# A change to a kernel

A Trainium2 kernel in Tile for eight cores. Each change is traced through the code before it is run; then its result is given, and at the end why.

## The inputs

From the reference program:

~~~python
kernel_name = 'mk_seq_preln_d1_jaxref_r8_865fb7'
~~~

The reference program's inputs, by name, type and shape, before any split over the cores:

~~~text
L0_attn_hidden_states: bfloat16 [8, 256, 256]
L0_attn_wq: bfloat16 [2048, 256]
L0_attn_wk: bfloat16 [512, 256]
L0_attn_wv: bfloat16 [512, 256]
L0_attn_wo: bfloat16 [256, 2048]
L0_attn_wq_s: bfloat16 [2048, 256]
L0_attn_wk_s: bfloat16 [512, 256]
L0_attn_wv_s: bfloat16 [512, 256]
L0_attn_wo_s: bfloat16 [256, 2048]
L0_ffn_gate_kernel: bfloat16 [256, 8]
L0_ffn_w0_kernel: bfloat16 [8, 256, 512]
L0_ffn_w1_kernel: bfloat16 [8, 256, 512]
L0_ffn_wo_kernel: bfloat16 [8, 512, 256]
~~~

## The kernel

This version passes the check below.

~~~python
import numpy as np
import ml_dtypes
from concourse import bass, mybir
from concourse.libnrt import PhysicalAddress, get_dma_mask_from_physical, logical_to_physical_core_id
F32 = mybir.dt.float32
BF = mybir.dt.bfloat16
AF = mybir.ActivationFunctionType
ALU = mybir.AluOpType
MESH = ("core_a", "core_b", "hbm")
SLOTS = 64
def input_shard_spec():
    return {"L0_attn_hidden_states": (MESH, None, None)}
def _consts():
    inv = 1.0 / 500000.0 ** (np.arange(0, 64, 2, dtype=np.float64) / 64)
    ang = np.arange(256, dtype=np.float64)[None, :] * inv[:, None]
    cos = np.tile(np.cos(ang), (4, 1))
    sin = np.tile(np.sin(ang), (4, 1))
    mask = np.where(np.arange(128)[:, None] > np.arange(128)[None, :], -1e30, 0.0)
    tri = np.triu(np.ones((128, 128)))
    slot = np.tile(np.arange(1, SLOTS + 1, dtype=np.float64), (128, 1))
    return np.concatenate([cos, cos, -sin, sin, np.eye(128), mask, mask, mask, mask, tri, slot], axis=1).astype(ml_dtypes.bfloat16)
def _address(arm, rank):
    logical = arm.logical - arm.logical % 8 + rank
    return PhysicalAddress.from_phys(logical_to_physical_core_id(logical, arm.node_id_4) % 128, node_id=arm.node_id_4)
def kernel(tc, ins, outs):
    nc = tc.nc
    x_d = ins["L0_attn_hidden_states"]
    out_d = outs[0]
    cst_d = nc.inline_tensor(_consts(), name="rope_ident")
    groups = [list(range(8))]
    from contextlib import ExitStack
    with ExitStack() as ctx:
        cp = ctx.enter_context(tc.sbuf_pool(name="cp", bufs=1))
        wp = ctx.enter_context(tc.sbuf_pool(name="wp", bufs=1))
        sm = ctx.enter_context(tc.sbuf_pool(name="sm", bufs=2))
        x_sb = cp.tile([128, 2, 256], BF, name="x_sb")
        nc.sync.dma_start(out=x_sb[:], in_=x_d[0].rearrange("(q p) c -> p q c", p=128))
        idt = cp.tile([128, 640], BF, name="idt")
        nc.scalar.dma_start(out=idt[:], in_=cst_d[:, 1024:1664])
        ident = idt[:, 0:128]
        cst = cp.tile([128, 1024], BF, name="cst")
        coscos = cst[:, 0:512].rearrange("p (a b) -> p a b", a=2)
        sinsin = cst[:, 512:1024].rearrange("p (a b) -> p a b", a=2)
        nc.scalar.preload_act_table(AF.Exp)
        wk_n = wp.tile([128, 4, 256], BF, name="wk_n")
        wq_n = [wp.tile([128, 4, 256], BF, name=f"wq_n{b}") for b in range(2)]
        wq_v = ins["L0_attn_wq"][:, :].rearrange("(n b p) c -> n p b c", p=128, n=4)
        nc.scalar.dma_start(out=wk_n[:], in_=ins["L0_attn_wk"][:, :].rearrange("(b p) c -> p b c", p=128))
        for b in range(2):
            nc.scalar.dma_start(out=wq_n[b][:], in_=wq_v[b])
        nc.scalar.dma_start(out=cst[:], in_=cst_d[:, 0:1024])
        wq_p = wp.tile([128, 2048], BF, name="wq_p")
        wq_g = ins["L0_attn_wq"][1024:2048, :].rearrange("(i jh d) c -> i d jh c", i=4, d=32)
        for i in range(4):
            nc.sync.dma_start(out=wq_p[32 * i:32 * i + 32, :].rearrange("p (a c) -> p a c", c=256), in_=wq_g[i])
        wqT = wp.tile([128, 2, 1024], BF, name="wqT")
        wqT1 = wp.tile([128, 16, 128], BF, name="wqT1")
        wvT = wp.tile([128, 2, 512], BF, name="wvT")
        woT = wp.tile([128, 16, 256], BF, name="woT")
        nc.sync.dma_start_transpose(out=wvT[:], in_=ins["L0_attn_wv"][:, :])
        nc.sync.dma_start_transpose(out=wqT1[:], in_=wq_p[:])
        nc.sync.dma_start_transpose(out=woT[:], in_=ins["L0_attn_wo"][:, :])
        gk = cp.tile([128, 2, 8], BF, name="gk")
        nc.sync.dma_start(out=gk[:], in_=ins["L0_ffn_gate_kernel"][:, :].rearrange("(k p) e -> p k e", p=128))
        dsp = cp.tile([128, 128 + SLOTS], BF, name="dsp")
        nc.sync.dma_start(out=dsp[:], in_=cst_d[:, 1664:1792 + SLOTS])
        w0, w1, wo = [], [], []
        for e in range(8):
            for lst, nm, k in ((w0, "w0", 2), (w1, "w1", 2), (wo, "wo", 4)):
                t = wp.tile([128, k, 1024 // k], BF, name=f"{nm}_{e}")
                nc.sync.dma_start(out=t[:], in_=ins[f"L0_ffn_{nm}_kernel"][e].rearrange("(k p) m -> p k m", p=128))
                lst.append(t)
        nhalf = cp.tile([128, 1], F32, name="nhalf")
        nc.gpsimd.memset(nhalf[:], -0.5)
        v_sb = cp.tile([128, 2, 8, 65], BF, name="v_sb")
        nc.gpsimd.memset(v_sb[:, :, :, 64:65], 1.0)
        def stats(src, q):
            st = sm.tile([128, 6], F32, name="st", tag="st", bufs=4)
            nc.vector.bn_stats(out=st[:], in_=src[:, q, :])
            return spread_of(st)
        def spread_of(st):
            mv = sm.tile([128, 2], F32, name="mv", tag="mv", bufs=4)
            rs = sm.tile([128, 1], F32, name="rs", tag="rs", bufs=4)
            nc.vector.bn_aggr(out=mv[:], in_=st[:])
            nc.vector.tensor_scalar(out=rs[:], in0=mv[:, 1:2], scalar1=1e-5, scalar2=None, op0=ALU.add)
            nc.gpsimd.tensor_tensor(out=rs[:], in0=rs[:], in1=nhalf[:], op=ALU.pow)
            return mv, rs
        def scale(dst, src, q, mv, rs):
            return nc.vector.tensor_scalar(out=dst[:, q, :], in0=src[:, q, :], scalar1=mv[:, 0:1], scalar2=rs[:, 0:1],
                                           op0=ALU.subtract, op1=ALU.mult)
        xn = cp.tile([128, 2, 256], BF, name="xn")
        for q in range(2):
            xn_ins = scale(xn, x_sb, q, *stats(x_sb, q))
        xnT = cp.tile([128, 2, 256], BF, name="xnT")
        wkT = wp.tile([128, 2, 1024 // 2], BF, name="wkT")
        kR = cp.tile([128, 2, 2, 256], BF, name="kR")
        qR = cp.tile([128, 8, 2, 256], BF, name="qR")
        o_sb = cp.tile([128, 2, 2048], BF, name="o_sb")
        oT = cp.tile([128, 2, 16, 128], BF, name="oT")
        x1 = cp.tile([128, 2, 256], F32, name="x1")
        rl_all = cp.tile([128, 16, 4, 1], F32, name="rl_all")
        ones = cp.tile([128, 1], BF, name="ones")
        nc.vector.memset(ones[:], 1.0)
        with tc.psum_pool(name="psA", bufs=2, reuse_waits="tile") as ps, tc.manual_schedule(engines={mybir.EngineType.PE, mybir.EngineType.Pool}):
            turn = [0]
            def mtile(dt, shape):
                if turn[0] is not None:
                    turn[0] += 1
                    if turn[0] % 2 == 0:
                        return ps.tile(shape, dt, name="ma", tag="a%d" % (turn[0] // 2 % 2), bufs=1)
                return ps.tile(shape, dt, name="m", tag="m", bufs=2)
            def w_transpose(src):
                m = mtile(BF, [128, 2, 512])
                for cc in range(2):
                    for b in range(4):
                        nc.tensor.transpose(m[:, cc, b * 128:(b + 1) * 128], src[:, b, cc * 128:(cc + 1) * 128], ident)
                return m
            def x_transpose():
                m = mtile(BF, [128, 2, 256])
                for q in range(2):
                    for cc in range(2):
                        nc.tensor.transpose(m[:, cc, q * 128:(q + 1) * 128], xn[:, q, cc * 128:(cc + 1) * 128], ident)
                nc.vector.tensor_copy(out=xnT[:], in_=m[:])
            rope_n = [0]
            def rope(m, dst):
                raw = sm.tile([128, 2, 256], BF, name="raw", tag="raw", bufs=4)
                t1 = sm.tile([128, 2, 256], BF, name="t1", tag="t1", bufs=4)
                t2 = sm.tile([128, 2, 256], BF, name="t2", tag="t2", bufs=4)
                nc.scalar.copy(out=raw[:], in_=m[:])
                nc.vector.tensor_tensor(out=t1[:], in0=raw[:], in1=coscos, op=ALU.mult)
                nc.vector.tensor_tensor(out=t2[:], in0=raw[:, ::-1, :], in1=sinsin, op=ALU.mult)
                rope_n[0] += 1
                eng = nc.gpsimd if 4 <= rope_n[0] <= 8 else nc.vector
                eng.tensor_tensor(out=dst, in0=t1[:], in1=t2[:], op=ALU.add)
            def proj(stat):
                m = mtile(F32, [128, 2, 256])
                for h in range(2):
                    for cc in range(2):
                        nc.tensor.matmul(m[:, h, :], lhsT=stat(h, cc), rhs=xnT[:, cc, :],
                                         start=cc == 0, stop=cc == 1)
                return m
            def wk_block():
                m = w_transpose(wk_n)
                for cc in range(2):
                    for G in range(2):
                        nc.scalar.copy(
                            out=wkT[:, cc, G * 256:(G + 1) * 256].rearrange("p (h i d) -> p i h d", h=2, i=4),
                            in_=m[:, cc, G * 256:(G + 1) * 256].rearrange("p (i h d) -> p i h d", i=4, h=2))
            def wq_block(b):
                m = w_transpose(wq_n[b])
                for cc in range(2):
                    dst = wqT[:, cc, :].rearrange("p (jh i d) -> p i jh d", jh=8, i=4)[:, 2 * b:2 * b + 2]
                    src = m[:, cc, :].rearrange("p (i jh d) -> p i jh d", i=2, jh=8)
                    if cc == 0:
                        nc.scalar.copy(out=dst, in_=src)
                    else:
                        nc.vector.tensor_copy(out=dst, in_=src)
            def q_tile(t):
                def stat(h, cc):
                    if t < 4:
                        c0 = t * 256 + h * 128
                        return wqT[:, cc, c0:c0 + 128]
                    return wqT1[:, (t - 4) * 4 + h * 2 + cc, :]
                rope(proj(stat), qR[:, t])
            def k_tile(G):
                rope(proj(lambda h, cc: wkT[:, cc, G * 256 + h * 128:G * 256 + h * 128 + 128]), kR[:, G])
            def v_proj(kt):
                m = mtile(F32, [128, 512])
                for cc in range(2):
                    nc.tensor.matmul(m[:], lhsT=xnT[:, cc, kt * 128:(kt + 1) * 128], rhs=wvT[:, cc, :],
                                     start=cc == 0, stop=cc == 1)
                nc.scalar.copy(out=v_sb[:, kt, :, 0:64], in_=m[:].rearrange("p (g d) -> p g d", g=8))
            def scores(u):
                G, cols = u
                n = len(cols) * 128
                P = sm.tile([128, 4, 512], BF, name="P", tag="P", bufs=3)
                sp = [ps.tile([128, 2, 512], F32, name="s", tag="s", bufs=2) for _ in range(2)]
                c = 0
                while c < len(cols):
                    t, qt, kt = cols[c]
                    w = 2 if cols[c + 1:c + 2] == [(t, qt + 1, kt)] else 1
                    for h in range(2):
                        for i in range(4):
                            r = slice(32 * i, 32 * i + 32)
                            nc.tensor.matmul(sp[i // 2][:, i % 2, c * 128:(c + w) * 128],
                                             lhsT=kR[r, G, h, kt * 128:(kt + 1) * 128],
                                             rhs=qR[r, t, h, qt * 128:(qt + w) * 128],
                                             start=h == 0 and c == 0, stop=False)
                    c += w
                diag = [c for c, (t, qt, kt) in enumerate(cols) if qt == kt]
                runs = [(0, 4)] if len(diag) == 4 else [(c, 1) for c in diag]
                for i in range(4):
                    for c, w in runs:
                        nc.tensor.matmul(sp[i // 2][:, i % 2, c * 128:(c + w) * 128], lhsT=ident,
                                         rhs=idt[:, 128:128 + w * 128], start=False, stop=c == runs[-1][0])
                for pr in range(2):
                    last_exp[0] = nc.scalar.activation(out=P[:, 2 * pr:2 * pr + 2, 0:n], in_=sp[pr][:, :, 0:n],
                                                       func=AF.Exp, scale=0.125)
                return u, P
            def attend(uP):
                (G, cols), P = uP
                for t, qt in sorted({(t, qt) for t, qt, kt in cols}):
                    o = mtile(F32, [128, 4, 65])
                    for i in range(4):
                        for kt in range(qt + 1):
                            c = cols.index((t, qt, kt)) * 128
                            nc.tensor.matmul(o[:, i, :], lhsT=P[:, i, c:c + 128], rhs=v_sb[:, kt, 4 * G + i, :],
                                             start=kt == 0, stop=kt == qt)
                    rl = rl_all[:, t * 2 + qt]
                    nc.vector.reciprocal(out=rl, in_=o[:, :, 64:65])
                    nc.vector.tensor_tensor(out=o_sb[:, qt, :].rearrange("p (g j d) -> p j g d", g=8, j=4)[:, t % 4, 4 * G:4 * G + 4, :],
                                            in0=o[:, :, 0:64], in1=rl.broadcast_to([128, 4, 64]), op=ALU.mult)
            def chunks(G, jp):
                return [(4 * G + i) * 2 + jp for i in range(4)]
            def o_transpose(G, pairs, dve=False):
                m = mtile(BF, [128, 8, 128])
                for x, (jp, qt) in enumerate(pairs):
                    for k, n in enumerate(chunks(G, jp)):
                        nc.tensor.transpose(m[:, x * 4 + k, :], o_sb[:, qt, n * 128:(n + 1) * 128], ident)
                for x, (jp, qt) in enumerate(pairs):
                    dst = oT[:, qt].rearrange("p (g jp) k -> p jp g k", jp=2)[:, jp, 4 * G:4 * G + 4, :]
                    (nc.scalar.copy if x and not dve else nc.vector.tensor_copy)(out=dst, in_=m[:, x * 4:x * 4 + 4])
            proj_out = {}
            def out_proj(qt, n0=0, n1=16):
                if n0 == 0:
                    proj_out[qt] = mtile(F32, [128, 256])
                for n in range(n0, n1):
                    nc.tensor.matmul(proj_out[qt][:], lhsT=oT[:, qt, n, :], rhs=woT[:, n, :], start=n == 0, stop=n == 15)
            def residual(qt):
                nc.vector.tensor_tensor(out=x1[:, qt, :], in0=proj_out[qt][:], in1=x_sb[:, qt, :], op=ALU.add)
            def moments(q):
                st = sm.tile([128, 6], F32, name="st", tag="st", bufs=4)
                nc.vector.bn_stats(out=st[:], in_=x1[:, q, :])
                return st
            def center(q, st):
                mv, rs = spread_of(st)
                nc.vector.tensor_scalar(out=xf[:, q, :], in0=x1[:, q, :], scalar1=mv[:, 0:1], scalar2=None, op0=ALU.subtract)
                return rs
            def high(q, rs):
                nc.vector.tensor_scalar(out=xh[:, q, :], in0=xf[:, q, :], scalar1=rs[:, 0:1], scalar2=None, op0=ALU.mult)
            def low(q, rs):
                nc.vector.scalar_tensor_tensor(out=xl[:, q, :], in0=xf[:, q, :], scalar=rs[:, 0:1], in1=xh[:, q, :],
                                               op0=ALU.mult, op1=ALU.subtract)
            halves = {}
            def x_tr_pe(q, lo=False):
                halves[q, lo] = m = mtile(BF, [128, 2, 128])
                for cc in range(2):
                    nc.tensor.transpose(m[:, cc, :], (xl if lo else xh)[:, q, cc * 128:(cc + 1) * 128], ident)
            def x_tr_out(q, lo=False):
                (nc.scalar.copy if lo else nc.vector.tensor_copy)(out=(xlT if lo else xhT)[:, q], in_=halves[q, lo][:])
            def x_tr(q, lo=False):
                x_tr_pe(q, lo)
                x_tr_out(q, lo)
            def spin(n):
                for k in range(n):
                    nc.tensor.matmul(warm[:, k % 2, :], lhsT=junk[:, 0:128], rhs=junk[:], start=True, stop=True)
            def logits(q):
                m = mtile(F32, [128, 8])
                for n in range(4):
                    nc.tensor.matmul(m[:], lhsT=(xhT, xlT)[n // 2][:, q, n % 2, :], rhs=gk[:, n % 2, :], start=n == 0, stop=n == 3)
                return m
            def top2(m):
                top = sm.tile([128, 8], F32, name="top")
                nc.vector.max(out=top[:], in_=m[:])
                return top
            def select(q, m, top):
                nc.vector.tensor_scalar(out=sel[:, q, :], in0=m[:], scalar1=top[:, 1:2], scalar2=None, op0=ALU.is_ge)
            def keep(m):
                lg = sm.tile([128, 8], F32, name="lg")
                nc.vector.tensor_copy(out=lg[:], in_=m[:])
                return lg
            th = cp.tile([128, 2, 2], F32, name="th")
            def lead(q, top):
                nc.vector.tensor_tensor(out=th[:, q, 0:1], in0=top[:, 0:1], in1=top[:, 1:2], op=ALU.subtract)
                nc.scalar.activation(out=th[:, q, 0:1], in_=th[:, q, 0:1], func=AF.Tanh, scale=0.5)
            def weights(args, gathered=True):
                c1 = sm.tile([128, 2, 8], F32, name="c1")
                for q, lg, top in args:
                    nc.vector.tensor_scalar(out=th[:, q, 1:2], in0=th[:, q, 0:1], scalar1=-0.5, scalar2=0.5, op0=ALU.mult, op1=ALU.add)
                    nc.vector.tensor_scalar(out=c1[:, q, :], in0=lg[:], scalar1=top[:, 0:1], scalar2=th[:, q, 0:1],
                                            op0=ALU.is_equal, op1=ALU.mult)
                for q, lg, top in args:
                    nc.vector.tensor_scalar(out=comb[:, q, :], in0=lg[:], scalar1=top[:, 1:2], scalar2=th[:, q, 1:2],
                                            op0=ALU.is_ge, op1=ALU.mult)
                for q, lg, top in args:
                    nc.vector.tensor_tensor(out=comb[:, q, :], in0=comb[:, q, :], in1=c1[:, q, :], op=ALU.add)
                    if gathered:
                        nc.gpsimd.tensor_tensor(
                            out=Wm[:, q].rearrange("p (a b) k -> p a b k", b=2),
                            in0=Pm[:, q].rearrange("p (a b) k -> p a b k", b=2),
                            in1=pairs(comb[:, q, :], q).unsqueeze(3).broadcast_to([128, 4, 2, SLOTS]), op=ALU.mult)
            def pairs(v, q):
                v = v.rearrange("p (a b) -> p a b", b=2)
                return v[:, :, ::-1] if q else v
            def count(q):
                m = mtile(F32, [128, 8])
                nc.tensor.matmul(m[:], lhsT=dsp[:, 0:128], rhs=sel[:, q, :], start=True, stop=True)
                return m
            def number(q, m):
                nc.vector.tensor_tensor(out=pos[:, q, :], in0=m[:], in1=sel[:, q, :], op=ALU.mult)
            def place(q):
                nc.vector.tensor_tensor(
                    out=Pm[:, q].rearrange("p (a b) k -> p a b k", b=2),
                    in0=dsp[:, 128:128 + SLOTS].unsqueeze(1).unsqueeze(1).broadcast_to([128, 4, 2, SLOTS]),
                    in1=pairs(pos[:, q, :], q).unsqueeze(3).broadcast_to([128, 4, 2, SLOTS]), op=ALU.is_equal)
            def gather(q):
                m = [mtile(F32, [128, 4, 2, SLOTS]) for _ in range(2)] if q else None
                if q == 0:
                    m2 = htile()
                    m = [m2[:, cc, :].rearrange("p (a b k) -> p a b k", a=4, b=2) for cc in range(2)]
                for cc in range(2):
                    nc.tensor.matmul(m[cc][:, :, :, :].rearrange("p a b k -> p (a b k)"), lhsT=xh[:, q, cc * 128:(cc + 1) * 128],
                                     rhs=Pm[:, q].rearrange("p e k -> p (e k)"), start=True, stop=True)
                for a in range(0, 4, 2 if q else 4):
                    b = a + 2 if q else 4
                    for cc in range(2):
                        dst = xg[:, cc].rearrange("p (a b) s k -> p a (b s) k", b=2)
                        dst = dst[:, :, 2:0:-1, :] if q else dst[:, :, 0::3, :]
                        (nc.vector.tensor_copy if q and cc else nc.scalar.copy)(out=dst[:, a:b], in_=m[cc][:, a:b])
            def unplace(q):
                m = mtile(BF, [128, 4, 128])
                for a in range(4):
                    nc.tensor.transpose(m[:, a, :], Wm[:, q, 2 * a:2 * a + 2, :].rearrange("p b k -> p (b k)"), ident)
                nc.vector.tensor_copy(out=WT[:, q], in_=m[:, 0:3])
                for b in range(2):
                    r = slice(b * 64, b * 64 + 64)
                    nc.vector.tensor_copy(out=WL[r, q, b ^ q, :], in_=m[r, 3, :])
            def up(q, e):
                return q, e, act(up_cols(htile(), e, lambda cc: xhT[:, q, cc, :], 0, 128))
            def htile():
                return ps.tile([128, 2, 512], F32, name="h", tag="s", bufs=2)
            def up_cols(h, e, rhs, c0, c1):
                for n, w_ in enumerate((w0, w1)):
                    for mc in range(4):
                        for cc in range(2):
                            nc.tensor.matmul(h[:, n, mc * 128 + c0:mc * 128 + c1], lhsT=w_[e][:, cc, mc * 128:(mc + 1) * 128],
                                             rhs=rhs(cc), start=cc == 0, stop=cc == 1)
                return h
            def slots(e, s0, s1):
                return lambda cc: xg[:, cc, e, s0:s1].rearrange("p s k -> p (s k)")
            def act(h, parts=1):
                sl = sm.tile([128, 512], BF, name="sl", tag="sl", bufs=3)
                it = sm.tile([128, 4, 128], BF, name="it", tag="it", bufs=3)
                nc.scalar.activation(out=sl[:], in_=h[:, 0, :], func=AF.Silu)
                w = 512 // parts
                for c in range(0, 512, w):
                    nc.vector.tensor_tensor(out=it[:].rearrange("p a b -> p (a b)")[:, c:c + w], in0=h[:, 1, c:c + w], in1=sl[:, c:c + w],
                                            op=ALU.mult)
                return it
            def up_half(e, q):
                b = (e & 1) ^ q
                h = early[e] if e in early else early.setdefault(e, htile())
                up_cols(h, e, slots(e, b, b + 1), b * 64, b * 64 + 64)
            def up_g(e):
                if e in early:
                    up_half(e, 1)
                    return e, act(early[e])
                return e, act(up_cols(htile(), e, slots(e, 0, 2), 0, 128), 2 if e == 7 else 1)
            pair_y = {}
            def down_g(e, it):
                y = mtile(F32, [128, 256])
                for k in range(4):
                    nc.tensor.matmul(y[:], lhsT=it[:, k, :], rhs=wo[e][:, k, :], start=k == 0, stop=k == 3)
                a, b = divmod(e, 2)
                if b == 0 or a == 3:
                    pair_y[e if a == 3 else a] = [sm.tile([128, 256], BF, name="ys", tag="ys", bufs=6) for _ in range(1 if a == 3 else 2)]
                if a == 3:
                    nc.scalar.copy(out=pair_y[e][0][:], in_=y[:])
                else:
                    nc.scalar.copy(out=pair_y[a][b][0:64, :], in_=y[0:64, :])
                    nc.scalar.copy(out=pair_y[a][1 - b][64:128, :], in_=y[64:128, :])
            def spread(acc, a):
                for q in range(2):
                    nc.tensor.matmul(acc[q][:], lhsT=WT[:, q, a, :] if a < 3 else WL[:, q, a - 6, :],
                                     rhs=pair_y[a][q if a < 3 else 0][:], start=False, stop=a == 7)
            def terms(q):
                nc.scalar.copy(out=xa[:, q, :], in_=x1[:, q, :])
                nc.gpsimd.tensor_tensor(out=xb[:, q, :], in0=x1[:, q, :], in1=xa[:, q, :], op=ALU.subtract)
            def down(q, e, it):
                y = mtile(F32, [128, 256])
                for k in range(4):
                    nc.tensor.matmul(y[:], lhsT=it[:, k, :], rhs=wo[e][:, k, :], start=k == 0, stop=k == 3)
                nc.vector.scalar_tensor_tensor(out=(ob if e == 7 else x2)[:, q, :], in0=y[:], scalar=comb[:, q, e:e + 1],
                                               in1=(x2 if e else x1)[:, q, :], op0=ALU.mult, op1=ALU.add)
            def checks():
                nc.vector.tensor_reduce(out=lim[:, 2:3], in_=pos[:], axis=mybir.AxisListType.XY, op=ALU.max)
                nc.vector.tensor_scalar(out=bad[:, 2:3], in0=lim[:, 2:3], scalar1=float(SLOTS), scalar2=None, op0=ALU.is_gt)
                nc.vector.tensor_tensor(out=bad[:, 1:2], in0=bad[:, 0:1], in1=bad[:, 2:3], op=ALU.add)
            def checks_sum():
                m = mtile(F32, [1, 2])
                nc.tensor.matmul(m[:], lhsT=ones[:], rhs=bad[:, 0:2], start=True, stop=True)
                nc.vector.tensor_copy(out=cnt[:], in_=m[:])
            def check_rows():
                flat = rl_all[:].rearrange("p a b c -> p (a b c)")
                nc.vector.tensor_reduce(out=lim[:, 0:1], in_=flat, axis=mybir.AxisListType.X, op=ALU.min)
                nc.vector.tensor_reduce(out=lim[:, 1:2], in_=flat, axis=mybir.AxisListType.X, op=ALU.max)
                nc.vector.tensor_scalar(out=bad[:, 2:3], in0=lim[:, 0:1], scalar1=1e-30, scalar2=None, op0=ALU.is_lt)
                nc.vector.tensor_scalar(out=bad[:, 1:2], in0=lim[:, 1:2], scalar1=1e30, scalar2=None, op0=ALU.is_gt)
                nc.vector.tensor_tensor(out=bad[:, 0:1], in0=bad[:, 2:3], in1=bad[:, 1:2], op=ALU.add)
            def safe_attention():
                for t in range(8):
                    G = t // 4
                    for i in range(4):
                        r = slice(32 * i, 32 * i + 32)
                        c0 = ((4 * G + i) * 4 + t % 4) * 64
                        for qt in range(2):
                            nk = (qt + 1) * 128
                            S = mtile(F32, [128, 256])
                            for h in range(2):
                                nc.tensor.matmul(S[:, 0:nk], lhsT=qR[r, t, h, qt * 128:(qt + 1) * 128], rhs=kR[r, G, h, 0:nk],
                                                 start=h == 0, stop=False)
                            nc.tensor.matmul(S[:, qt * 128:nk], lhsT=idt[:, 128:256], rhs=ident, start=False, stop=True)
                            mx = sm.tile([128, 2], F32, name="mx")
                            nc.vector.tensor_reduce(out=mx[:, 0:1], in_=S[:, 0:nk], axis=mybir.AxisListType.X, op=ALU.max)
                            nc.vector.tensor_scalar(out=mx[:, 1:2], in0=mx[:, 0:1], scalar1=-0.125, scalar2=None, op0=ALU.mult)
                            Ps = sm.tile([128, 2, 128], BF, name="Ps")
                            nc.scalar.activation(out=Ps[:, 0:qt + 1, :].rearrange("p a b -> p (a b)"), in_=S[:, 0:nk], func=AF.Exp,
                                                 bias=mx[:, 1:2], scale=0.125)
                            pm = mtile(BF, [128, 2, 128])
                            pT = sm.tile([128, 2, 128], BF, name="pT")
                            for kt in range(qt + 1):
                                nc.tensor.transpose(pm[:, kt, :], Ps[:, kt, :], ident)
                            nc.vector.tensor_copy(out=pT[:, 0:qt + 1, :], in_=pm[:, 0:qt + 1, :])
                            o = mtile(F32, [128, 65])
                            for kt in range(qt + 1):
                                nc.tensor.matmul(o[:], lhsT=pT[:, kt, :], rhs=v_sb[:, kt, 4 * G + i, :], start=kt == 0, stop=kt == qt)
                            nc.vector.reciprocal(out=mx[:, 0:1], in_=o[:, 64:65])
                            nc.vector.tensor_scalar(out=o_sb[:, qt, c0:c0 + 64], in0=o[:, 0:64], scalar1=mx[:, 0:1], scalar2=None,
                                                    op0=ALU.mult)
                for qt in range(2):
                    for G in range(2):
                        o_transpose(G, [(0, qt), (1, qt)])
                    out_proj(qt)
                    residual(qt)
                    rs = center(qt, moments(qt))
                    high(qt, rs)
                    low(qt, rs)
                    x_tr(qt)
                    x_tr(qt, True)
                    m = logits(qt)
                    top = top2(m)
                    lead(qt, top)
                    weights([(qt, keep(m), top)], False)
            def dense_moe():
                for qt in range(2):
                    for e in range(8):
                        down(*up(qt, e))
            last_exp = [None]
            U = [(0, [(t, 0, 0), (t, 1, 0), (t, 1, 1)]) for t in range(4)]
            U.append((1, [(t, 0, 0) for t in range(4, 8)]))
            U += [(1, [(t, 1, kt) for t in (a, a + 1) for kt in range(2)]) for a in (4, 6)]
            xh = cp.tile([128, 2, 256], BF, name="xh")
            xf = cp.tile([128, 2, 256], F32, name="xf")
            xl = cp.tile([128, 2, 256], BF, name="xl")
            xhT = cp.tile([128, 2, 2, 128], BF, name="xhT")
            xlT = cp.tile([128, 2, 2, 128], BF, name="xlT")
            comb = cp.tile([128, 2, 8], F32, name="comb")
            lim = cp.tile([128, 3], F32, name="lim")
            bad = cp.tile([128, 4], BF, name="bad")
            cnt = cp.tile([1, 2], mybir.dt.int32, name="cnt")
            x2 = cp.tile([128, 2, 256], F32, name="x2")
            sel = cp.tile([128, 2, 8], BF, name="sel")
            pos = cp.tile([128, 2, 8], BF, name="pos")
            Pm = cp.tile([128, 2, 8, SLOTS], BF, name="Pm")
            Wm = cp.tile([128, 2, 8, SLOTS], BF, name="Wm")
            xg = cp.tile([128, 2, 8, 2, SLOTS], BF, name="xg")
            WT = cp.tile([128, 2, 3, 128], BF, name="WT")
            WL = cp.tile([128, 2, 2, 128], BF, name="WL")
            xa = cp.tile([128, 2, 256], BF, name="xa")
            xb = cp.tile([128, 2, 256], BF, name="xb")
            ob = cp.tile([128, 2, 256], BF, name="ob")
            every = [cp.tile([128, 7, 256], BF, name=f"every{q}") for q in range(2)]
            junk = cp.tile([128, 512], BF, name="junk")
            nc.vector.memset(junk[:], 0.0)
            jp = ps.tile([128, 2, 512], F32, name="jp", tag="s", bufs=2)
            for n in range(9):
                nc.tensor.matmul(jp[:, n % 2, :], lhsT=junk[:, 0:128], rhs=junk[:], start=True, stop=True)
            with tc.issue_after(xn_ins.ins):
                wk_block()
            x_transpose()
            wq_block(0)
            wq_block(1)
            k_tile(0)
            q_tile(0)
            q_tile(1)
            v_proj(0)
            v_proj(1)
            q_tile(2)
            p0 = scores(U[0])
            q_tile(3)
            p1 = scores(U[1])
            attend(p0)
            k_tile(1)
            q_tile(4)
            p2 = scores(U[2])
            attend(p1)
            q_tile(5)
            q_tile(6)
            q_tile(7)
            p3 = scores(U[3])
            attend(p2)
            o_transpose(0, [(0, 0), (0, 1)])
            p4 = scores(U[4])
            attend(p3)
            p5 = scores(U[5])
            o_transpose(0, [(1, 0), (1, 1)])
            attend(p4)
            p6 = scores(U[6])
            o_transpose(1, [(0, 0), (1, 0)], True)
            attend(p5)
            with tc.issue_after(last_exp[0].ins):
                nc.scalar.preload_act_table(AF.Silu)
                attend(p6)
                ET = mybir.EngineType
                early = {}
                with tc.manual_schedule(engines={ET.PE, ET.Pool, ET.DVE, ET.Activation}):
                    out_proj(0, 0, 8)
                    check_rows()
                    o_transpose(1, [(0, 1), (1, 1)])
                    out_proj(0, 8)
                    residual(0)
                    out_proj(1)
                    warm = ps.tile([128, 2, 512], F32, name="warm", tag="s", bufs=2)
                    r0 = center(0, moments(0))
                    terms(0)
                    high(0, r0)
                    residual(1)
                    x_tr_pe(0)
                    spin(3)
                    m1 = moments(1)
                    low(0, r0)
                    r1 = center(1, m1)
                    terms(1)
                    nc.gpsimd.memset(WL[:], 0.0)
                    x_tr_out(0)
                    x_tr(0, True)
                    spin(2)
                    l0 = logits(0)
                    spin(3)
                    t0 = top2(l0)
                    high(1, r1)
                    select(0, l0, t0)
                    low(1, r1)
                    g0 = keep(l0)
                    x_tr(1)
                    c0 = count(0)
                    spin(1)
                    x_tr(1, True)
                    number(0, c0)
                    place(0)
                    spin(2)
                    l1 = logits(1)
                    turn[0] = None
                    acc = [ps.tile([128, 256], F32, name=f"acc{q}", tag=f"a{q}", bufs=1) for q in range(2)]
                    for n, x_ in enumerate((xa, xb)):
                        for q in range(2):
                            nc.tensor.matmul(acc[q][:], lhsT=ident, rhs=x_[:, q, :], start=n == 0, stop=False)
                    t1 = top2(l1)
                    select(1, l1, t1)
                    gather(0)
                    c1 = count(1)
                    spin(2)
                    lead(0, t0)
                    g1 = keep(l1)
                    number(1, c1)
                    place(1)
                    lead(1, t1)
                    gather(1)
                    up_half(0, 0)
                    weights([(0, g0, t0), (1, g1, t1)])
                    hs = []
                    for e in range(8):
                        hs.append(up_g(e))
                        if e > 0:
                            down_g(*hs[e - 1])
                        if e == 1:
                            checks()
                        if e == 2:
                            unplace(0)
                        if e == 3:
                            unplace(1)
                            checks_sum()
                        if e in (4, 5, 7):
                            spread(acc, e - 4 if e < 6 else 2)
                        if e == 5:
                            engines = [ET.PE, ET.Activation, ET.DVE, ET.Pool]
                            n_redo = nc.values_load(cnt[0:1, 1:2], engines=engines, min_val=0, max_val=512)
                    spread(acc, 6)
                    down_g(*hs[7])
                    spread(acc, 7)
                    nc.vector.tensor_copy(out=ob[:, 0, :], in_=acc[0][:])
                    nc.scalar.copy(out=ob[:, 1, :], in_=acc[1][:])
                with tc.If(n_redo > 0, preferred_fallthrough_block=False):
                    n_unsafe = nc.values_load(cnt[0:1, 0:1], engines=engines, min_val=0, max_val=256)
                    with tc.If(n_unsafe > 0):
                        safe_attention()
                    dense_moe()
            with tc.collective(replica_groups=groups, shared_outs=[h[:] for h in every], sems=2) as cc:
                for arm in tc.SwitchCoreId([mybir.EngineType.Pool, mybir.EngineType.SP], n=128):
                    rank = arm.logical % 8
                    root = _address(arm, 0)
                    if rank:
                        for q in range(2):
                            cc.remote_dma(every[q][:, rank - 1, :], ob[:, q, :], remote_sem=cc.sems[q], pid=root.pnc,
                                          routing_id=root.rid, dma_engine_mask=get_dma_mask_from_physical(arm.pa.phys, root.phys))
                    else:
                        nc.sync.dma_start(out=out_d[0].rearrange("(q p) d -> p q d", p=128), in_=ob[:])
                        cc.wait_entry_barrier(synchronizes=[h[:] for h in every])
                        total = sum(get_dma_mask_from_physical(_address(arm, r).phys, arm.pa.phys).bit_count() for r in range(1, 8))
                        for q in range(2):
                            cc.wait_inc(cc.sems[q], total, acquire=[every[q][:]])
                            nc.sync.dma_start(out=out_d[1:8, q * 128:(q + 1) * 128, :].rearrange("r p d -> p r d"), in_=every[q][:])
~~~

## The check

Each version is built for the chip and then run in the instruction-level simulator with its race detector on. The run must end, and the outputs must be finite and agree with the reference within bounds. A version can fail by a data race, a semaphore race, a deadlock, NaN or inf, wrong values, a read of memory that it has not written, or a refusal by the build. The simulator fills memory that was never written with NaN and refuses most reads of bytes that still belong to an earlier tile. Tile gives a tile its slot at its first write; tiles of one tag take their slots in the order in which the code first writes them, while other ready work may be reordered; a deadlock over slots is found when the kernel is built.

## Change 1, to the kernel above

~~~diff
--- before.py
+++ after.py
@@ -53,6 +53,8 @@
         wq_g = ins["L0_attn_wq"][1024:2048, :].rearrange("(i jh d) c -> i d jh c", i=4, d=32)
         for i in range(4):
             nc.sync.dma_start(out=wq_p[32 * i:32 * i + 32, :].rearrange("p (a c) -> p a c", c=256), in_=wq_g[i])
+        gk = cp.tile([128, 2, 8], BF, name="gk")
+        nc.sync.dma_start(out=gk[:], in_=ins["L0_ffn_gate_kernel"][:, :].rearrange("(k p) e -> p k e", p=128))
         wqT = wp.tile([128, 2, 1024], BF, name="wqT")
         wqT1 = wp.tile([128, 16, 128], BF, name="wqT1")
         wvT = wp.tile([128, 2, 512], BF, name="wvT")
@@ -60,8 +62,6 @@
         nc.sync.dma_start_transpose(out=wvT[:], in_=ins["L0_attn_wv"][:, :])
         nc.sync.dma_start_transpose(out=wqT1[:], in_=wq_p[:])
         nc.sync.dma_start_transpose(out=woT[:], in_=ins["L0_attn_wo"][:, :])
-        gk = cp.tile([128, 2, 8], BF, name="gk")
-        nc.sync.dma_start(out=gk[:], in_=ins["L0_ffn_gate_kernel"][:, :].rearrange("(k p) e -> p k e", p=128))
         dsp = cp.tile([128, 128 + SLOTS], BF, name="dsp")
         nc.sync.dma_start(out=dsp[:], in_=cst_d[:, 1664:1792 + SLOTS])
         w0, w1, wo = [], [], []
@@ -226,38 +226,38 @@
                     proj_out[qt] = mtile(F32, [128, 256])
                 for n in range(n0, n1):
                     nc.tensor.matmul(proj_out[qt][:], lhsT=oT[:, qt, n, :], rhs=woT[:, n, :], start=n == 0, stop=n == 15)
+            gc = cp.tile([128, 2, 2, 8], BF, name="gc")
+            def gate_terms():
+                m = mtile(F32, [128, 8])
+                for cc in range(2):
+                    nc.tensor.matmul(m[:], lhsT=mean_w[:], rhs=gk[:, cc, :], start=cc == 0, stop=cc == 1)
+                gf = sm.tile([128, 2, 8], F32, name="gf")
+                nc.vector.tensor_tensor(out=gf[:], in0=gk[:], in1=m[:].unsqueeze(1).broadcast_to([128, 2, 8]), op=ALU.subtract)
+                nc.vector.tensor_copy(out=gc[:, 0], in_=gf[:])
+                nc.vector.tensor_tensor(out=gc[:, 1], in0=gf[:], in1=gc[:, 0], op=ALU.subtract)
             def residual(qt):
-                nc.vector.tensor_tensor(out=x1[:, qt, :], in0=proj_out[qt][:], in1=x_sb[:, qt, :], op=ALU.add)
-            def moments(q):
-                st = sm.tile([128, 6], F32, name="st", tag="st", bufs=4)
-                nc.vector.bn_stats(out=st[:], in_=x1[:, q, :])
-                return st
-            def center(q, st):
-                mv, rs = spread_of(st)
-                nc.vector.tensor_scalar(out=xf[:, q, :], in0=x1[:, q, :], scalar1=mv[:, 0:1], scalar2=None, op0=ALU.subtract)
+                for dst in (xa, x1):
+                    nc.vector.tensor_tensor(out=dst[:, qt, :], in0=proj_out[qt][:], in1=x_sb[:, qt, :], op=ALU.add)
+                nc.vector.tensor_tensor(out=xb[:, qt, :], in0=x1[:, qt, :], in1=xa[:, qt, :], op=ALU.subtract)
+            def normalize(q):
+                mv, rs = stats(x1, q)
+                nc.gpsimd.tensor_scalar(out=xh[:, q, :], in0=x1[:, q, :], scalar1=mv[:, 0:1], scalar2=rs[:, 0:1],
+                                        op0=ALU.subtract, op1=ALU.mult)
                 return rs
-            def high(q, rs):
-                nc.vector.tensor_scalar(out=xh[:, q, :], in0=xf[:, q, :], scalar1=rs[:, 0:1], scalar2=None, op0=ALU.mult)
-            def low(q, rs):
-                nc.vector.scalar_tensor_tensor(out=xl[:, q, :], in0=xf[:, q, :], scalar=rs[:, 0:1], in1=xh[:, q, :],
-                                               op0=ALU.mult, op1=ALU.subtract)
-            halves = {}
-            def x_tr_pe(q, lo=False):
-                halves[q, lo] = m = mtile(BF, [128, 2, 128])
+            def transposed(src, dst, q):
+                m = mtile(BF, [128, 2, 128])
                 for cc in range(2):
-                    nc.tensor.transpose(m[:, cc, :], (xl if lo else xh)[:, q, cc * 128:(cc + 1) * 128], ident)
-            def x_tr_out(q, lo=False):
-                (nc.scalar.copy if lo else nc.vector.tensor_copy)(out=(xlT if lo else xhT)[:, q], in_=halves[q, lo][:])
-            def x_tr(q, lo=False):
-                x_tr_pe(q, lo)
-                x_tr_out(q, lo)
+                    nc.tensor.transpose(m[:, cc, :], src[:, q, cc * 128:(cc + 1) * 128], ident)
+                nc.scalar.copy(out=dst[:, q], in_=m[:])
             def spin(n):
                 for k in range(n):
                     nc.tensor.matmul(warm[:, k % 2, :], lhsT=junk[:, 0:128], rhs=junk[:], start=True, stop=True)
             def logits(q):
                 m = mtile(F32, [128, 8])
-                for n in range(4):
-                    nc.tensor.matmul(m[:], lhsT=(xhT, xlT)[n // 2][:, q, n % 2, :], rhs=gk[:, n % 2, :], start=n == 0, stop=n == 3)
+                terms = [(xaT, 0), (xaT, 1), (xbT, 0)]
+                for n, (src, g) in enumerate(terms):
+                    for cc in range(2):
+                        nc.tensor.matmul(m[:], lhsT=src[:, q, cc, :], rhs=gc[:, g, cc, :], start=n == cc == 0, stop=n == 2 and cc == 1)
                 return m
             def top2(m):
                 top = sm.tile([128, 8], F32, name="top")
@@ -270,8 +270,9 @@
                 nc.vector.tensor_copy(out=lg[:], in_=m[:])
                 return lg
             th = cp.tile([128, 2, 2], F32, name="th")
-            def lead(q, top):
-                nc.vector.tensor_tensor(out=th[:, q, 0:1], in0=top[:, 0:1], in1=top[:, 1:2], op=ALU.subtract)
+            def lead(q, top, rs):
+                nc.vector.tensor_scalar(out=th[:, q, 0:1], in0=top[:, 0:1], scalar1=top[:, 1:2], scalar2=rs[:, 0:1],
+                                        op0=ALU.subtract, op1=ALU.mult)
                 nc.scalar.activation(out=th[:, q, 0:1], in_=th[:, q, 0:1], func=AF.Tanh, scale=0.5)
             def weights(args, gathered=True):
                 c1 = sm.tile([128, 2, 8], F32, name="c1")
@@ -373,9 +374,6 @@
                 for q in range(2):
                     nc.tensor.matmul(acc[q][:], lhsT=WT[:, q, a, :] if a < 3 else WL[:, q, a - 6, :],
                                      rhs=pair_y[a][q if a < 3 else 0][:], start=False, stop=a == 7)
-            def terms(q):
-                nc.scalar.copy(out=xa[:, q, :], in_=x1[:, q, :])
-                nc.gpsimd.tensor_tensor(out=xb[:, q, :], in0=x1[:, q, :], in1=xa[:, q, :], op=ALU.subtract)
             def down(q, e, it):
                 y = mtile(F32, [128, 256])
                 for k in range(4):
@@ -432,17 +430,16 @@
                         o_transpose(G, [(0, qt), (1, qt)])
                     out_proj(qt)
                     residual(qt)
-                    rs = center(qt, moments(qt))
-                    high(qt, rs)
-                    low(qt, rs)
-                    x_tr(qt)
-                    x_tr(qt, True)
+                    rs = normalize(qt)
+                    transposed(xa, xaT, qt)
+                    transposed(xb, xbT, qt)
                     m = logits(qt)
                     top = top2(m)
-                    lead(qt, top)
+                    lead(qt, top, rs)
                     weights([(qt, keep(m), top)], False)
             def dense_moe():
                 for qt in range(2):
+                    transposed(xh, xhT, qt)
                     for e in range(8):
                         down(*up(qt, e))
             last_exp = [None]
@@ -450,10 +447,11 @@
             U.append((1, [(t, 0, 0) for t in range(4, 8)]))
             U += [(1, [(t, 1, kt) for t in (a, a + 1) for kt in range(2)]) for a in (4, 6)]
             xh = cp.tile([128, 2, 256], BF, name="xh")
-            xf = cp.tile([128, 2, 256], F32, name="xf")
-            xl = cp.tile([128, 2, 256], BF, name="xl")
             xhT = cp.tile([128, 2, 2, 128], BF, name="xhT")
-            xlT = cp.tile([128, 2, 2, 128], BF, name="xlT")
+            xaT = cp.tile([128, 2, 2, 128], BF, name="xaT")
+            xbT = cp.tile([128, 2, 2, 128], BF, name="xbT")
+            mean_w = cp.tile([128, 128], BF, name="mean_w")
+            nc.gpsimd.memset(mean_w[:], 1.0 / 256)
             comb = cp.tile([128, 2, 8], F32, name="comb")
             lim = cp.tile([128, 3], F32, name="lim")
             bad = cp.tile([128, 4], BF, name="bad")
@@ -505,6 +503,7 @@
             p5 = scores(U[5])
             o_transpose(0, [(1, 0), (1, 1)])
             attend(p4)
+            gate_terms()
             p6 = scores(U[6])
             o_transpose(1, [(0, 0), (1, 0)], True)
             attend(p5)
@@ -521,56 +520,48 @@
                     residual(0)
                     out_proj(1)
                     warm = ps.tile([128, 2, 512], F32, name="warm", tag="s", bufs=2)
-                    r0 = center(0, moments(0))
-                    terms(0)
-                    high(0, r0)
+                    r0 = normalize(0)
+                    transposed(xa, xaT, 0)
+                    transposed(xb, xbT, 0)
+                    spin(2)
                     residual(1)
-                    x_tr_pe(0)
-                    spin(3)
-                    m1 = moments(1)
-                    low(0, r0)
-                    r1 = center(1, m1)
-                    terms(1)
+                    transposed(xa, xaT, 1)
+                    l0 = logits(0)
+                    t0 = top2(l0)
+                    select(0, l0, t0)
+                    spin(1)
+                    transposed(xb, xbT, 1)
+                    c0 = count(0)
+                    spin(2)
+                    r1 = normalize(1)
                     nc.gpsimd.memset(WL[:], 0.0)
-                    x_tr_out(0)
-                    x_tr(0, True)
-                    spin(2)
-                    l0 = logits(0)
-                    spin(3)
-                    t0 = top2(l0)
-                    high(1, r1)
-                    select(0, l0, t0)
-                    low(1, r1)
+                    number(0, c0)
                     g0 = keep(l0)
-                    x_tr(1)
-                    c0 = count(0)
-                    spin(1)
-                    x_tr(1, True)
-                    number(0, c0)
-                    place(0)
-                    spin(2)
+                    turn[0] = None
                     l1 = logits(1)
-                    turn[0] = None
+                    lead(0, t0, r0)
                     acc = [ps.tile([128, 256], F32, name=f"acc{q}", tag=f"a{q}", bufs=1) for q in range(2)]
                     for n, x_ in enumerate((xa, xb)):
                         for q in range(2):
                             nc.tensor.matmul(acc[q][:], lhsT=ident, rhs=x_[:, q, :], start=n == 0, stop=False)
                     t1 = top2(l1)
                     select(1, l1, t1)
+                    c1 = count(1)
+                    place(0)
+                    spin(2)
                     gather(0)
-                    c1 = count(1)
-                    spin(2)
-                    lead(0, t0)
-                    g1 = keep(l1)
                     number(1, c1)
                     place(1)
-                    lead(1, t1)
+                    g1 = keep(l1)
+                    lead(1, t1, r1)
                     gather(1)
                     up_half(0, 0)
                     weights([(0, g0, t0), (1, g1, t1)])
                     hs = []
                     for e in range(8):
                         hs.append(up_g(e))
+                        if e == 4:
+                            checks_sum()
                         if e > 0:
                             down_g(*hs[e - 1])
                         if e == 1:
@@ -579,7 +570,6 @@
                             unplace(0)
                         if e == 3:
                             unplace(1)
-                            checks_sum()
                         if e in (4, 5, 7):
                             spread(acc, e - 4 if e < 6 else 2)
                         if e == 5:
~~~

### Trace

1. Hunks in order.
- The `gk` tile and its DMA move ahead of the transposing DMAs on the sync queue.
- `gate_terms` (one `mtile`, `gf`, `gc`) appears. `residual` now writes `xa`, `x1` and `xb`. `normalize` and `transposed` replace `moments/center/high/low/x_tr*`. `logits` runs six matmuls.
- `lead` gains `rs`, and `terms` is removed.
- `safe_attention` uses the new helpers, and `dense_moe` builds `xhT`.
- `xf`, `xl`, `xlT` go. `xaT`, `xbT`, `mean_w` arrive.
- `gate_terms()` is called after `attend(p4)`, which shifts the `turn` parity by one.
- The router section is reordered: `turn[0] = None` now precedes `logits(1)`, and the last `spin(2)` precedes `gather(0)`.
- `checks_sum` moves from e==3 to e==4, before `down_g`.

2. Names and first writers.
- `gc` is written by the two last lines of `gate_terms`: `gc[:, 0]`, then `gc[:, 1]`. Both are [128,2,8], and together they fill the tile.
- `mean_w` is filled by `nc.gpsimd.memset(mean_w[:], 1.0 / 256)`. The value is a power of two, hence exact in bf16.
- `xaT`, `xbT` and `mean_w` are bound in Python before any helper naming them is called.
- `terms` inside `logits` is a local list. No printed call to `moments`, `center`, `high`, `low`, `x_tr` or the old `terms(q)` remains.
- Does `dense_moe` read an unwritten `xhT`? `transposed(xh, xhT, qt)` precedes `up(qt, e)`, and `xh` comes from `normalize` in the main path or again in `safe_attention`. That is written before it is read.

3. Gate arithmetic.
- `mean_w` contracted with `gk[:, cc, :]` over cc=0,1 gives sum(g)/256 on all 128 output partitions, so `gf` is g − mean(g).
- The sum over c of (x−mean x)·g equals the sum of x·(g−mean g), so the logits are right up to the positive factor rs. The top two and the `is_ge` selection do not change under that factor.
- `lead` computes (top0 − top1)·rs before Tanh with scale 0.5, which restores the factor. `weights` compares `lg` with `top`, both copied from the same unscaled PSUM values.
- Precision: x is xa+xb and the gate is gc0+gc1. Only xb·gc1 is dropped, a product of two bf16 residues near 2^-18 relative. The earlier form carried xh+xl, with an error of about the same size. A flipped selection needs a near tie, so a small numeric risk remains.

4. The accumulation flags in `logits`: `start=n == cc == 0` is true only at n=0, cc=0. `stop` is true only at n=2, cc=1. The four middle matmuls accumulate. One group owns its bank, so no second `first_mm` clears its bits; the Trainium skill's PSUM page makes that the hazard of sharing a bank.

5. Operand rules.
- `normalize` runs `nc.gpsimd.tensor_scalar` on `x1`, `mv`, `rs` and `xh`, all SBUF, so the bar on GPSIMD touching PSUM is not met. Both pointer scalars are F32.
- `gf` takes `gk` from SBUF and `m` from PSUM: one PSUM tensor input. Each `residual` add also has one PSUM input.
- `lead` has F32 scalars `top[:,1:2]` and `rs`.
- The bf16 PE transposes write unit-step runs of 128 into bf16 tiles, an even count. Every DVE operand starts at partition 0.

6. Space. Per partition, `xf` (2048 B), `xl` (1024) and `xlT` (1024) go. `xaT`, `xbT` (2048 together), `mean_w` (256), `gc` (64) and two `gf` (128) come. SBUF use falls. PSUM keeps its tags: m 2, a0 and a1 1 each, s 2×2, which is 8 banks.

7. Parity by hand. Old numbering holds through `attend(p4)`: tiles 27 m, 28 a0, 29 m, 30 a1.
- `gate_terms` is 31 m, and `o_transpose(1, ...)` is 32 a0. `attend(p5)` takes 33 m, 34 a1; `attend(p6)` takes 35 m, 36 a0.
- `proj_out[0]` is 37 m, the next `o_transpose` 38 a1, `proj_out[1]` 39 m.
- `xa` of q0 is 40 a0, `xb` of q0 41 m, `xa` of q1 42 a1, `l0` 43 m, `xb` of q1 44 a0, `c0` 45 m.
- After `None`: `l1` m, `c1` m, and `acc` takes a0, a1.

8. Can both m slots be held by the two `proj_out` tiles when PE needs a third? Tile 41 needs 37 gone. Its readers are the first two DVE adds of `residual(0)`, issued before. Tile 43 needs 39 or 41 gone: DVE reaches `residual(1)` after the statistics of q0, which wait on no later PE work. PE finished `out_proj(1)` earlier, so both slots come free.

9. Router cycle test, with PE, Pool, DVE and ACT in code order.
- `l0` needs `xaT`, `xbT` of q0, copied by ACT at once. It also stands behind `transposed(xa, xaT, 1)`, which needs `residual(1)`. DVE does `residual(1)` before `top2(l0)`.
- `count(0)` needs `select(0)`, which precedes it, and the slot of 41, freed by ACT.
- `l1` needs an m slot: `number(0, c0)` and `keep(l0)` are both before `l1` and depend only on `c0` and `l0`.
- `count(1)` then finds the other slot free.
- `gather(1)` wants two m tiles. `l1` ends with `keep(l1)` and `c1` with `number(1, c1)`, both on DVE before `gather(1)`.
No edge points from these back to later PE work.

10. Do `acc` tiles collide with a0 and a1 users? a0 held 44 and a1 held 42. Each is freed by the ACT copy in `transposed`, and `lead(0)`'s Tanh comes after both copies on ACT. The `acc` matmuls read `xa`, `xb` of both q, all written by `residual`. With `None` set, no later `mtile` can ask for a0 or a1.

11. Tag s. `warm` takes a slot after the U[6] tiles, and its last `spin(2)` is now before `gather(0)`. `gather(0)` takes the other slot, `up_half(0, 0)` takes `warm`'s, and `up_g(1)` takes `gather(0)`'s after its ACT copies. The chain advances.

12. `rs`, `mv` and `st` have bufs=4: two uses for `xn`, then r0 and r1. r0 stays live until `lead(0, t0, r0)`, and no fifth allocation occurs on the main path. In `safe_attention`, the fifth and sixth reuse the `xn` tiles, long finished.

13. `checks_sum` at e=4. `bad` is complete from `check_rows` and `checks()` at e=1. The m order is `down_g(2)`, `unplace(1)`, `checks_sum`, `down_g(3)`: the first is freed by ACT copies, the second by DVE copies, both issued at e=3. `cnt` is written on DVE at e=4, and `values_load` comes at e=5. The DVE product of `up_g(4)` precedes the copy, and its matmuls precede `checks_sum` on PE.

14. DMA move. `gk` is a plain load placed between `wq_p` loads and transposes; all three transposes still issue from sync alone, so there is no second transposing stream. `gate_terms` waits on the `gk` load as a tracked dependency. `memset(WL)` on Pool still precedes the `unplace` writes.

15. Weighing. No missing writer, illegal operand or slot cycle was found. The riskiest access is `l1` taking an m slot while `l0` and `c0` occupy both; it is closed by `number(0, c0)` and `g0 = keep(l0)` standing before it. What remains is the dropped xb·gc1 term and a two-scalar Pool instruction about which the Trainium skill does not say more. The forecast is a pass.

Verdict before the run: it passes the check (chance of passing: 88 in 100).

### Result

The version passed the check.

## Why change 1 passed

A near version deadlocked:

~~~text
concourse.bass_interp.DeadlockException: Deadlock detected!
Tile acc1_976 (needed by I-978, InstMatmult from kernel.py::546) is waiting for a slot of tag 'a1' of pool 'psA' (bufs=1); all of that tag's slots are held by ma_964.
If the tiles on a line above must be live at the same time, raise bufs= for their tag or give some of them another tag.
Core 0, ins I-979, InstMatmult from kernel.py::546 deadlocked waiting for instruction I-978, InstMatmult from kernel.py::546 to start in instruction I-979
Core 0, ins I-980, InstMatmult from kernel.py::546 deadlocked waiting for instruction I-978, InstMatmult from kernel.py::546 to start in instruction I-980
[cut]
~~~

From that version to this one:

~~~diff
--- before.py
+++ after.py
@@ -537,8 +537,8 @@
                     nc.gpsimd.memset(WL[:], 0.0)
                     number(0, c0)
+                    g0 = keep(l0)
+                    turn[0] = None
                     l1 = logits(1)
-                    g0 = keep(l0)
                     lead(0, t0, r0)
-                    turn[0] = None
                     acc = [ps.tile([128, 256], F32, name=f"acc{q}", tag=f"a{q}", bufs=1) for q in range(2)]
                     for n, x_ in enumerate((xa, xb)):
~~~

The easiest place to break is the slot that `l1 = logits(1)` takes just before the `acc` tiles. The rule is in the code: while `turn[0]` is a number, `mtile` sends every even-numbered tile to `a0` or `a1`, each `bufs=1`. The check's text adds that a tile gets its slot at its first write.

Counting `mtile` calls, `c0` is tile 45, so a numbered `l1` would be 46: even, and 46 // 2 % 2 = 1, tag `a1`. In the kernel before the change `l1` was tile 45, hence `m`; the added `gate_terms()` call shifts it by one.

The near version called `logits(1)` before `turn[0] = None`. Its message says `acc1_976` waits for `a1`, held by `ma_964`; by the count, `l1` is the last `a1` tile before `acc1`. The slot is freed only after `g1 = keep(l1)`. That stands on DVE behind `number(1, c1)`, which needs `count(1)`, which stands on PE behind the `acc` matmuls: a cycle.

Here `turn[0] = None` comes first, so `l1` takes tag `m`. The earlier holders of `a0` and `a1`, tiles 44 and 42, are drained by the ACT copies in `transposed`. The moved `g0 = keep(l0)` does not decide it: it is a DVE copy and `logits(1)` issues only on PE, so the move changes no engine's order.

On a chip. No chip run of this version is shown, and a pass in the simulator leaves that open.

The trace in hindsight. The forecast was right. Steps 7 and 10 decided it: the numbering to 45, "After `None`: `l1` m", and "no later `mtile` can ask for a0 or a1". The numbering recounts correctly, but the trace never numbered `l1` as 46 on `a1`, and step 15 ranked the `m` slot as the riskiest access, so the real danger was only partly named.

Step 5: "Every DVE operand starts at partition 0" is false; in `unplace` the copies with b = 1 use `slice(64, 128)`. Step 3: "Only xb·gc1 is dropped" is too strong; `xb` and `gc[:, 1]` are bf16 tiles, so their own rounding is lost as well, at about the same relative size.

The pass settles step 3's doubt about a flipped selection for these inputs, and step 15's doubt about the two-scalar Pool instruction in the simulator only.

To carry over. When a change adds a call to an allocator that alternates tags by a counter, recount the tag of every later tile, above all one still awaiting its reader when a single-buffer tag is taken for a long-lived accumulator.
